# A change to a kernel

A Trainium2 kernel in Tile for eight cores. Each change is traced through the code before it is run; then its result is given, and at the end why.

## The inputs

From the reference program:

~~~python
kernel_name = 'mk_seq_postln_d1_jaxref_r8_e8b795'
~~~

The reference program's inputs, by name, type and shape, before any split over the cores:

~~~text
L0_attn_x: bfloat16 [4, 1024, 128]
L0_attn_Wqa: bfloat16 [128, 64]
L0_attn_Wqb: bfloat16 [64, 128]
L0_attn_Wkva: bfloat16 [128, 32]
L0_attn_Wkvb: bfloat16 [32, 64]
L0_attn_Wout: bfloat16 [128, 128]
L0_attn_bout: bfloat16 [128]
L0_ffn_Wqkv: bfloat16 [6, 128, 3072]
L0_ffn_q_scale: bfloat16 [6, 64]
L0_ffn_k_scale: bfloat16 [6, 64]
L0_ffn_Wo: bfloat16 [6, 1024, 128]
L0_ffn_ln_g: bfloat16 [6, 128]
L0_ffn_ln_b: bfloat16 [6, 128]
L0_ffn_W1: bfloat16 [6, 128, 682]
L0_ffn_b1: bfloat16 [6, 682]
L0_ffn_W2: bfloat16 [6, 341, 128]
L0_ffn_b2: bfloat16 [6, 128]
~~~

## The kernel

This version passes the check below. Parts that the changes do not touch are left out, as marked.

~~~python
import numpy as np
import ml_dtypes
import concourse.bass as bass
from concourse import mybir
bf = mybir.dt.bfloat16
f32 = mybir.dt.float32
AF = mybir.ActivationFunctionType
ALU = mybir.AluOpType
AX = mybir.AxisListType
PSUM = bass.MemoryType.PSUM
NEG = -30000.0
DEPTH = 6
def input_shard_spec():
    return {
        "L0_attn_x": (("core_a", "core_b"), None, None),
        "L0_attn_Wqb": (None, "hbm"),
        "L0_attn_Wkvb": (None, "hbm"),
        "L0_attn_Wout": ("hbm", None),
    }
def _bf(a):
    return np.ascontiguousarray(np.asarray(a, np.float32).astype(ml_dtypes.bfloat16))
def _tables():
# ... lines 23 to 31 left out
    base = (2 * j + 0.4 * 64) / (1.4 * 64)
    def rot(theta, sc=1.0):
        m = np.zeros((128, 128))
        for hp in range(2):
            a = 64 * hp + j
            b = a + 32
            m[a, a] = np.cos(theta) * sc
            m[b, a] = -np.sin(theta) * sc
            m[b, b] = np.cos(theta) * sc
            m[a, b] = np.sin(theta) * sc
        return m
    R = np.zeros((128, 64, 128))
# ... lines 44 to 48 left out
    b4 = np.tile(base, 4)[:, None]
# ... lines 50 to 81 left out
def kernel(tc, ins, outs):
    nc = tc.nc
    T = {k: nc.inline_tensor(v, name="tab_" + k) for k, v in _tables().items()}
    pid = nc.partition_id()
    half = pid % 2
    pair = (pid // 2) * 2
    X = ins["L0_attn_x"]
    out = outs[0]
    from contextlib import ExitStack
    with ExitStack() as st:
        cp = st.enter_context(tc.tile_pool(name="const", bufs=1))
        wp = st.enter_context(tc.tile_pool(name="work", bufs=2))
        sp = st.enter_context(tc.tile_pool(name="state", bufs=1))
        lp_ = st.enter_context(tc.tile_pool(name="layer", bufs=2))
        pbig = st.enter_context(tc.tile_pool(name="pbig", bufs=3, space=PSUM))
        psml = st.enter_context(tc.tile_pool(name="psml", bufs=2, space=PSUM))
        def big(shape=(128, 1024), dt=f32):
            return pbig.tile(list(shape), dt, tag="big", name="big")
        def small(shape, dt=f32):
            return psml.tile(list(shape), dt, tag="small", name="small")
        def ctile(name, shape, dt=bf, src=None, eng=None):
            t = cp.tile(list(shape), dt, name=name)
            if src is not None:
                (eng or nc.sync).dma_start(out=t[:], in_=src)
            return t
        xB = cp.tile([128, 8, 128], bf, name="xB")
        nc.sync.dma_start(out=xB[:], in_=X[0].rearrange("(c p) d -> p c d", p=128))
        ident = ctile("ident", (128, 128), src=T["ident"][:, :], eng=nc.scalar)
        WA = cp.tile([128, 96], bf, name="WA")
        nc.scalar.dma_start(out=WA[:, 0:64], in_=ins["L0_attn_Wqa"][:, :])
        nc.scalar.dma_start(out=WA[:, 64:96], in_=ins["L0_attn_Wkva"][:, :])
        WB = cp.tile([96, 64], bf, name="WB")
# ... lines 114 to 119 left out
        prow = cp.tile([31, 128], bf, name="prow")
# ... lines 121 to 123 left out
        for i, nm in ((18, "L0_ffn_q_scale"), (24, "L0_ffn_k_scale")):
# ... lines 125 to 127 left out
        qsb = cp.tile([128, 12, 64], bf, name="qsb")
# ... lines 129 to 137 left out
        mask0 = cp.tile([128, 64], bf, name="mask0")
        nc.sync.dma_start(out=mask0[:], in_=T["mask2"][bass.ds(half, 1)].rearrange("o p f -> (o p) f"))
        flag = cp.tile([128, 1], f32, name="flag")
        nc.sync.dma_start(out=flag[:], in_=T["flag"][bass.ds(half, 1)].rearrange("o p f -> (o p) f"))
        Wl, Wol, W1l, W1g, W2l = {}, {}, {}, {}, {}
        b1r = cp.tile([6, DEPTH, 128], bf, name="b1r")
        nc.gpsimd.memset(b1r[:], 0.0)
        R = ctile("R", (128, 64, 128))
        M = ctile("M", (128, 128))
        sqk = ctile("sqk", (128, 2, 64), f32)
        def load_layer(l):
            w = lp_.tile([128, 3072], bf, tag="Wqkv", name="Wqkv")
            wo = lp_.tile([128, 8, 128], bf, tag="Wo", name="Wo")
            w1 = lp_.tile([128, 6, 128], bf, tag="W1", name="W1")
            w2 = lp_.tile([128, 3, 128], bf, tag="W2", name="W2")
            Wl[l], Wol[l], W1l[l], W2l[l] = w, wo, w1, w2
            W1g[l] = lp_.tile([128, 6, 128], bf, tag="W1g", name="W1g")
            nc.gpsimd.memset(w1[:, 2, 64:128], 0.0)
            nc.gpsimd.memset(w1[:, 5, 64:128], 0.0)
            nc.gpsimd.memset(w2[64:128, 2, :], 0.0)
            nc.sync.dma_start(out=Wl[l][:], in_=ins["L0_ffn_Wqkv"][l])
            nc.sync.dma_start(out=Wol[l][:], in_=ins["L0_ffn_Wo"][l].rearrange("(t p) d -> p t d", p=128))
            W1 = ins["L0_ffn_W1"][l]
            for hf in range(2):
                o = 341 * hf
                nc.sync.dma_start(out=W1l[l][:, 3 * hf : 3 * hf + 2, :], in_=W1[:, o : o + 256].rearrange("p (i c) -> p i c", i=2))
                nc.sync.dma_start(out=W1l[l][:, 3 * hf + 2, 0:85], in_=W1[:, o + 256 : o + 341])
                b1 = ins["L0_ffn_b1"][l]
                nc.sync.dma_start(out=b1r[3 * hf : 3 * hf + 2, l, :], in_=b1[o : o + 256].rearrange("(i c) -> i c", i=2))
                nc.sync.dma_start(out=b1r[3 * hf + 2 : 3 * hf + 3, l, 0:85], in_=b1[o + 256 : o + 341].unsqueeze(0))
            W2 = ins["L0_ffn_W2"][l]
            nc.sync.dma_start(out=W2l[l][:, 0:2, :], in_=W2[0:256].rearrange("(i p) d -> p i d", p=128))
            nc.sync.dma_start(out=W2l[l][0:85, 2, :], in_=W2[256:341])
# ... lines 171 to 175 left out
        recy = [sp.tile([128, 8, 2, 128], bf, name=f"recy{s}") for s in range(4)]
        rech = [sp.tile([128, 8, 48], bf, name=f"rech{l}") for l in range(DEPTH)]
        recp = [sp.tile([128, 8, 16], bf, name=f"recp{l}") for l in range(DEPTH)]
        recf = [sp.tile([128, 8, 128], bf, name=f"recf{s}") for s in range(4)]
# ... lines 180 to 183 left out
        semof = {id(r): cc.sems[i] for i, r in enumerate(allrec)}
        def bcast(rec, src):
            if len(rec.shape) == 4:
                cc.remote_dma_broadcast_einops(rec[:], src, remote_sem=semof[id(rec)], repeat="R p a f -> S p R a f")
            else:
                cc.remote_dma_broadcast_einops(rec[:], src, remote_sem=semof[id(rec)], repeat="R p f -> S p R f")
            cc.wait_inc(semof[id(rec)], 16, acquire=[rec[:]])
        ppsum = small((128, 31), bf)
        nc.tensor.transpose(ppsum[:], prow[:], ident[0:31, 0:31])
        pc = cp.tile([128, 31], f32, name="pc")
        nc.vector.tensor_copy(pc[:], ppsum[:])
        pcb = cp.tile([128, 31], bf, name="pcb")
        nc.vector.tensor_copy(pcb[:], ppsum[:])
        def clampsmall(t, n):
            m = wp.tile([128, 768], f32, tag="clm", name="clm", bufs=1)
            nc.vector.tensor_tensor(m[:, :n], t, t, ALU.mult)
            nc.vector.tensor_scalar(m[:, :n], m[:, :n], 1e-30, 1e-15, ALU.is_lt, ALU.mult)
            nc.vector.tensor_tensor(t, t, m[:, :n], ALU.add)
        clampsmall(pc[:, 18:30], 12)
        clampsmall(qsb[:].rearrange("p a b -> p (a b)"), 768)
        nw = cp.tile([128, 12], f32, name="nw")
        nc.vector.tensor_tensor(nw[:], pc[:, 18:30], pc[:, 18:30], ALU.mult)
        nc.vector.reciprocal(nw[:], nw[:])
        nsel = cp.tile([128, 12, 2], bf, name="nsel")
        for hp in range(2):
            nc.vector.tensor_scalar(nsel[:, :, hp], nw[:], hsel[:, hp : hp + 1], None, ALU.mult)
        mhalf = cp.tile([128, 128], f32, name="mhalf")
        nc.gpsimd.memset(mhalf[:], -0.5)
        ones = cp.tile([128, 1], bf, name="ones")
        nc.gpsimd.memset(ones[:], 1.0)
        biasT = cp.tile([6, DEPTH, 128], bf, name="biasT")
        def prep_layer(l):
            W = Wl[l]
            for i, o in ((l, 0), (6 + l, 1024)):
                v = W[:, o : o + 1024].rearrange("p (h d) -> p h d", d=64)
                nc.gpsimd.tensor_tensor(v, v, qsb[:, i, :].unsqueeze(1).to_broadcast([128, 16, 64]), ALU.mult)
            bp = small((128, 6))
            for i in range(6):
                nc.tensor.matmul(bp[:, i : i + 1], W1l[l][:, i, :], pcb[:, 6 + l : 7 + l], start=True, stop=True)
            bs = wp.tile([128, 6], bf, tag="bs", name="bs")
            nc.vector.tensor_copy(bs[:], bp[:])
            bt = small((6, 128), bf)
            nc.tensor.transpose(bt[:], bs[:], ident[:])
            nc.vector.tensor_tensor(biasT[:, l, :], bt[:], b1r[:, l, :], ALU.add)
            nc.gpsimd.tensor_scalar(
                W1g[l][:].rearrange("p a b -> p (a b)"), W1l[l][:].rearrange("p a b -> p (a b)"), pc[:, l : l + 1], None, ALU.mult
            )
        WQ = cp.tile([96, 80], bf, name="WQ")
        WR = cp.tile([96, 80], bf, name="WR")
# ... lines 233 to 237 left out
        WV = cp.tile([96, 16], bf, name="WV")
# ... lines 239 to 243 left out
        xT = cp.tile([128, 8, 128], bf, name="xT")
# ... lines 245 to 252 left out
        AT = cp.tile([96, 1024], bf, name="AT")
        nc.scalar.activation(AT[:], ap_[:], AF.Copy)
        qkp = big((80, 1024))
        qkr = big((80, 1024))
        for i in range(2):
            nc.tensor.matmul(qkp[:, 512 * i : 512 * i + 512], WQ[:], AT[:, 512 * i : 512 * i + 512], start=True, stop=True)
            nc.tensor.matmul(qkr[:, 512 * i : 512 * i + 512], WR[:], AT[:, 512 * i : 512 * i + 512], start=True, stop=True)
        t1 = cp.tile([80, 1024], bf, name="t1")
        t2 = cp.tile([80, 1024], bf, name="t2")
        qk = cp.tile([80, 1024], bf, name="qk")
        nc.vector.tensor_tensor(t1[:], qkp[:], ropec[:], ALU.mult)
        nc.vector.tensor_tensor(t2[:], qkr[:], ropes[:], ALU.mult)
        nc.vector.tensor_tensor(qk[:], t1[:], t2[:], ALU.add)
        KZ = cp.tile([64, 4, 1024], bf, name="KZ")
        nc.gpsimd.memset(KZ[:], 0.0)
        for g in range(2):
            for a in range(4):
                r = 32 * g + 8 * a
                (nc.sync if a % 2 else nc.scalar).dma_start(out=KZ[r : r + 8, a, :], in_=qk[64 + 8 * g : 72 + 8 * g, :])
        Vx = cp.tile([128, 8, 2, 9], bf, name="Vx")
        nc.vector.memset(Vx[:], 1.0)
        vps = small((128, 8, 16))
        for c in range(8):
            nc.tensor.matmul(vps[:, c, :], AT[64:96, 128 * c : 128 * c + 128], WV[64:96, :], start=True, stop=True)
        nc.vector.tensor_copy(Vx[:, :, :, 0:8], vps[:].rearrange("p c (g d) -> p c g d", g=2))
        linv1 = sp.tile([128, 8, 8], f32, name="linv1")
        ymsg = [sp.tile([128, 2, 128], bf, name=f"ymsg{s}") for s in range(4)]
        for s in (3, 0, 1, 2):
            for hf in range(2):
                c = s + 4 * hf
                O = small((128, 8, 9))
                for kc in range(c + 1):
                    S = big((128, 2, 4, 128))
                    diag = kc == c
                    if diag:
                        for g in range(2):
                            nc.tensor.matmul(
                                S[:, g], ident[:], causal[:].unsqueeze(1).to_broadcast([128, 4, 128]),
                                start=True, stop=False, skip_group_check=True,
                            )
                    for a in range(4):
                        for g in range(2):
                            nc.tensor.matmul(
                                S[:, g, a, :], KZ[32 * g : 32 * g + 32, a, 128 * kc : 128 * kc + 128],
                                qk[32 * g : 32 * g + 32, 128 * c : 128 * c + 128],
                                start=not diag, stop=True, skip_group_check=True,
                            )
                    PT = wp.tile([128, 8, 128], bf, tag="PT2", name="PT1", bufs=3)
# ... lines 301 to 309 left out
                at = wp.tile([128, 64], bf, tag="at1", name="at1")
# ... lines 311 to 316 left out
                ats = wp.tile([64, 128], bf, tag="ats1", name="ats1")
# ... lines 318 to 324 left out
        def layernorm(out_ap, xc):
            xcs = wp.tile([128, 128], f32, tag="xcs", name="xcs")
            nc.scalar.activation(xcs[:], xc[:], AF.Copy)
            sq = wp.tile([128, 128], bf, tag="fsq", name="fsq")
            nc.scalar.activation(sq[:], xc[:], AF.Square)
            vp = small((128, 1))
            nc.tensor.matmul(vp[:], sq[:], meanm[:, 0:1], start=True, stop=True)
            v = wp.tile([128, 1], f32, tag="rv", name="rv")
            nc.vector.tensor_scalar(v[:], vp[:], 1e-5, None, ALU.add)
            r = wp.tile([128, 1], f32, tag="rr", name="rr")
            nc.gpsimd.tensor_tensor(r[:], v[:], mhalf[:, 0:1], ALU.pow)
            rB = small((128, 128))
            nc.tensor.transpose(rB[:], r[:].to_broadcast([128, 128]), identf[:])
            nc.vector.tensor_tensor(out_ap, xcs[:], rB[:], ALU.mult)
        x1 = [sp.tile([128, 128], f32, name=f"x1_{s}") for s in range(4)]
        def first_ln(s):
            y = wp.tile([128, 128], f32, tag="y1", name="y1")
            a = recy[s][:, bass.ds(pair, 1), bass.ds(half, 1), :].rearrange("p a b f -> p (a b f)")
            b = recy[s][:, bass.ds(pair + 1, 1), bass.ds(half, 1), :].rearrange("p a b f -> p (a b f)")
            nc.vector.tensor_tensor(y[:], a, b, ALU.add)
            z = wp.tile([128, 128], f32, tag="z1", name="z1")
            xo = xT[:, bass.ds(half * 4 + s, 1), :].rearrange("p a f -> p (a f)")
            nc.vector.scalar_tensor_tensor(z[:], y[:], pc[:, 30:31], xo, ALU.add, ALU.add)
            zc = small((128, 128))
            nc.tensor.matmul(zc[:], cenf[:], z[:], start=True, stop=True)
            layernorm(x1[s][:], zc)
        def make_xs(x, xs):
            nc.gpsimd.tensor_copy(xs[0:64, 0:128], x[0:64, :])
            nc.gpsimd.tensor_copy(xs[64:128, 1:129], x[64:128, :])
        xs_cur = [None] * 4
        def new_xs(s, tag):
            t = wp.tile([128, 129], bf, tag=f"{tag}{s}", name=f"{tag}{s}", bufs=2)
            return t
        first_done = {}
        def layer_input(l, s, x):
            xs = new_xs(s, "xsa")
            make_xs(x, xs)
            xs_cur[s] = xs
            if s == 3:
                nc.gpsimd.memset(xs[0:64, 128:129], 0.0)
                m = wp.tile([128, 48], bf, tag="hmsg", name="hmsg", bufs=2)
                nc.gpsimd.memset(m[:], 0.0)
                nc.gpsimd.tensor_copy(m[:, 0:33], xs[:, 96:129])
                bcast(rech[l], m[:])
        xcur = list(x1)
        for s in (3, 0, 1, 2):
            first_ln(s)
            layer_input(0, s, x1[s])
        linv2 = sp.tile([128, DEPTH * 4, 16], bf, name="linv2")
        def qk_norm_rot(l, xs_ap, n, rows, halo):
            W = Wl[l]
            qn = wp.tile([128, 1 if halo else 2, 8, n], bf, tag=f"qn_{n}", name="qn", bufs=1 if halo else 2)
            sqs = {}
            q1s = {}
            for nm, o in (("k", 1024),) if halo else (("q", 0), ("k", 1024)):
                ps = big((128, 8, n)) if n == 128 else small((128, 8, n))
                for t in range(8):
                    nc.tensor.matmul(ps[:, t, :], W[:, o + 128 * t : o + 128 * t + 128], xs_ap, start=True, stop=True)
                q1 = wp.tile([128, 8, n], bf, tag=f"{nm}1_{n}", name=f"{nm}1")
                nc.scalar.activation(q1[:], ps[:], AF.Copy)
                sq = wp.tile([128, 8, n], bf, tag=f"{nm}sq_{n}", name=f"{nm}sq")
                eng = nc.vector if nm == "q" else nc.gpsimd
                eng.tensor_tensor(sq[:], q1[:], q1[:], ALU.mult)
                q1s[nm], sqs[nm] = q1, sq
            n2 = small((n, 32))
            c0 = 16 if halo else 0
            for nm in sqs:
                i0 = 0 if nm == "q" else 16
                pi = l if nm == "q" else 6 + l
                for t in range(8):
                    nc.tensor.matmul(n2[:, i0 + 2 * t : i0 + 2 * t + 2], sqs[nm][:, t, :], nsel[:, pi, :], start=True, stop=True)
            nv = wp.tile([n, 32], f32, tag=f"nv{n}", name="nv")
            nc.vector.tensor_scalar(nv[:, c0:32], n2[:, c0:32], 1e-24, None, ALU.max)
            ln = wp.tile([n, 32], f32, tag=f"ln{n}", name="ln")
            nc.scalar.activation(ln[:, c0:32], nv[:, c0:32], AF.Ln)
            rb = wp.tile([n, 32], bf, tag=f"rb{n}", name="rb")
            nc.scalar.activation(rb[:, c0:32], ln[:, c0:32], AF.Exp, scale=-0.5)
            for nm in sqs:
                i0 = 0 if nm == "q" else 16
                rp = small((128, 8, n), bf)
                for t in range(8):
                    for hp in range(2):
                        i1 = i0 + 2 * t + hp
                        nc.tensor.transpose(
                            rp[64 * hp : 64 * hp + 64, t, :], rb[:, i1 : i1 + 1].to_broadcast([n, 64]), ident[0:n, 0:n],
                            tile_position=(0, 64 * hp),
                        )
                nc.vector.tensor_tensor(qn[:, 1 if nm == "k" and not halo else 0], q1s[nm][:], rp[:], ALU.mult)
            return qn
        def rotate(qn):
            src = qn[:].rearrange("p a t (b i) -> p (a t b) i", i=64)
            o = wp.tile([128, 2, 8, 128], bf, tag="qkr", name="qkr")
            dst = o[:].rearrange("p a t (b hh i) -> p a (t b) hh i", b=2, hh=2)
            for hh in range(2):
                ps = big((128, 32, 32))
                for i in range(32):
                    nc.tensor.matmul(
                        ps[:, i, :], R[:, 32 * hh + i, :], src[:, :, 32 * hh + i], start=True, stop=True, skip_group_check=True
                    )
                nc.vector.tensor_tensor(
                    dst[:, :, :, hh, :], ps[:].rearrange("p i (a tb) -> p a tb i", a=2),
                    sqk[:, :, 32 * hh : 32 * hh + 32].unsqueeze(2).to_broadcast([128, 2, 16, 32]), ALU.mult,
                )
            return o
        def rotate_halo(kn):
            ps = small((128, 32, 8))
            for i in range(32):
                nc.tensor.matmul(ps[:, i, :], R[:, 32 + i, :], kn[:, :, i], start=True, stop=True, skip_group_check=True)
            o = wp.tile([128, 8, 32], bf, tag="kh", name="kh", bufs=1)
            nc.vector.tensor_tensor(
                o[:], ps[:].rearrange("p i t -> p t i"), sqk[:, 1, 32:64].unsqueeze(1).to_broadcast([128, 8, 32]), ALU.mult
            )
            return o
        prev = {}
        def attention(l, s, x):
            W = Wl[l]
            VY = wp.tile([128, 1024], bf, tag="VY", name="VY")
            xs = xs_cur[s]
            if s == 0:
                hx = wp.tile([128, 48], bf, tag="hx", name="hx")
                hsrc = rech[l][:, bass.ds(pair, 1), :].rearrange("p a f -> p (a f)")
                nc.vector.tensor_scalar(hx[:], hsrc, flag[:, 0:1], None, ALU.mult)
                nc.gpsimd.tensor_copy(xs[64:128, 0:1], hx[64:128, 32:33])
                h = qk_norm_rot(l, hx[:, 0:32], 32, 32, True)
                kh = rotate_halo(h[:, 0])
                kp = small((128, 8, 32))
                nc.tensor.matmul(kp[:], M[:], kh[:], start=True, stop=True)
                kpv = wp.tile([128, 8, 32], bf, tag="kpvh", name="kpvh")
                nc.scalar.activation(kpv[:], kp[:], AF.Copy)
                prev["kp"] = kpv[:]
                vh = big((32, 1024))
                for i in range(2):
                    nc.tensor.matmul(vh[:, 512 * i : 512 * i + 512], hx[:, 0:32], W[:, 2048 + 512 * i : 2560 + 512 * i], start=True, stop=True)
                nc.scalar.activation(VY[0:32, :], vh[:], AF.Copy)
            else:
                nc.gpsimd.tensor_copy(xs[64:128, 0:1], xs_cur[s - 1][64:128, 128:129])
                nc.sync.dma_start(out=VY[0:32, :], in_=prev["V"][96:128, :])
            xa = xs[:, 0:128]
            vps_ = big()
            for i in range(2):
                nc.tensor.matmul(vps_[:, 512 * i : 512 * i + 512], xa, W[:, 2048 + 512 * i : 2560 + 512 * i], start=True, stop=True)
            V = wp.tile([128, 1024], bf, tag="V", name="V", bufs=3)
            nc.scalar.activation(V[:], vps_[:], AF.Copy)
            nc.sync.dma_start(out=VY[32:128, :], in_=V[0:96, :])
            qkn = qk_norm_rot(l, xa, 128, 128, False)
            qkr = rotate(qkn)
            q, k = qkr[:, 0], qkr[:, 1]
            kpp = small((128, 8, 2, 32))
            nc.tensor.matmul(
                kpp[:], M[:], k.rearrange("p t (b two i) -> p t b two i", two=2, i=32)[:, :, :, 1, :], start=True, stop=True
            )
            kp = wp.tile([128, 8, 2, 32], bf, tag="kp", name="kp", bufs=3)
            nc.scalar.activation(kp[:], kpp[:], AF.Copy)
            S = big((128, 2, 8, 2, 32))
            mk = mask0 if s == 0 else mask
            for hp in range(2):
                nc.tensor.matmul(
                    S[:, hp].rearrange("p t r i -> p t (r i)"), ident[:], mk[:].unsqueeze(1).to_broadcast([128, 8, 64]),
                    start=True, stop=False, skip_group_check=True,
                )
            kpold = prev["kp"]
            for t in range(8):
                for hp in range(2):
                    pr = slice(64 * hp, 64 * hp + 64)
                    def kb(b):
                        return k[pr, t, 32 * b : 32 * b + 32]
                    lx = [kb(0), kb(1), kb(2), kb(3)]
                    qx = [1, 1, 3, 3]
                    ly = [kpold[pr, t, :], kb(0), kp[pr, t, 0, :], kb(2)]
                    qy = [0, 0, 2, 2]
                    for r, (ls, qs) in enumerate(((lx, qx), (ly, qy))):
                        for b in range(4):
                            nc.tensor.matmul(
                                S[32 * b : 32 * b + 32, hp, t, r, :], ls[b], q[pr, t, 32 * qs[b] : 32 * qs[b] + 32],
                                start=False, stop=True, skip_group_check=True, tile_position=(64 * hp, 32 * b),
                            )
            prev["kp"] = kp[:, :, 1, :]
            prev["V"] = V
            PT = wp.tile([128, 2, 8, 2, 32], bf, tag="PT2", name="PT2", bufs=3)
            nc.scalar.activation(PT[:].rearrange("p a b c d -> p (a b c d)"), S[:].rearrange("p a b c d -> p (a b c d)"), AF.Exp, scale=8.0)
            O = big((128, 2, 8, 2, 32))
            lpA = small((128, 16))
            lpB = small((128, 16))
            for t in range(8):
                for hp in range(2):
                    for qb in range(4):
                        rt = qb // 2
                        rows = slice(64 * rt, 64 * rt + 64)
                        reg = 0 if qb % 2 else 1
                        vt = V if qb % 2 else VY
                        h = 2 * t + hp
                        nc.tensor.matmul(
                            O[64 * hp : 64 * hp + 64, rt, t, qb % 2, :], vt[rows, 64 * h : 64 * h + 64], PT[rows, hp, t, reg, :],
                            start=True, stop=True, skip_group_check=True, tile_position=(64 * rt, 64 * hp),
                        )
            for t in range(8):
                for hp in range(2):
                    for qb in range(4):
                        rt = qb // 2
                        rows = slice(64 * rt, 64 * rt + 64)
                        reg = 0 if qb % 2 else 1
                        h = 2 * t + hp
                        lp = lpB if rt else lpA
                        nc.tensor.matmul(
                            lp[32 * qb : 32 * qb + 32, h : h + 1], PT[rows, hp, t, reg, :], ones[rows, :],
                            start=True, stop=True, skip_group_check=True, tile_position=(64 * rt, 32 * qb),
                        )
            li = linv2[:, 4 * l + s, :]
# ... lines 533 to 535 left out
            osb = wp.tile([128, 8, 2, 64], bf, tag="osb", name="osb")
            nc.scalar.activation(
                osb[:].rearrange("p t r i -> p r t i"), O[:].rearrange("p r t b i -> p r t (b i)"), AF.Copy
            )
            lb = small((128, 8, 128), bf)
            for t in range(8):
                for hp in range(2):
                    nc.tensor.transpose(
                        lb[64 * hp : 64 * hp + 64, t, :], li[:, 2 * t + hp : 2 * t + hp + 1].to_broadcast([128, 64]), ident[:],
                        tile_position=(0, 64 * hp),
                    )
            aT = wp.tile([128, 8, 128], bf, tag="aT", name="aT")
            nc.vector.tensor_tensor(aT[:], osb[:].rearrange("p t r i -> p t (r i)"), lb[:], ALU.mult)
            yp = small((128, 128))
            for t in range(8):
                nc.tensor.matmul(yp[:], Wol[l][:, t, :], aT[:, t, :], start=(t == 0), stop=(t == 7))
            xm = wp.tile([128, 128], f32, tag=f"xm{s}", name="xm")
            nc.vector.tensor_tensor(xm[:], yp[:], x[:], ALU.add)
            return xm
        xs2 = [None] * 4
        def ffn_input(l, s, xm):
            xs = new_xs(s, "xsf")
            xs2[s] = xs
            make_xs(xm, xs)
            if s == 3:
                m = wp.tile([128, 16], bf, tag="pmsg", name="pmsg")
                nc.gpsimd.memset(m[:], 0.0)
                nc.gpsimd.tensor_copy(m[64:128, 0:1], xs[64:128, 128:129])
                bcast(recp[l], m[:])
        def ffn(l, s, xm):
            xs = xs2[s]
            if s == 0:
                hsrc = recp[l][64:128, bass.ds(pair, 1), 0:1].rearrange("p a f -> p (a f)")
                nc.vector.tensor_scalar(xs[64:128, 0:1], hsrc, flag[64:128, 0:1], None, ALU.mult)
            else:
                nc.gpsimd.tensor_copy(xs[64:128, 0:1], xs2[s - 1][64:128, 128:129])
            xc = small((128, 128))
            nc.tensor.matmul(xc[:], cen[:], xs[:, 0:128], start=True, stop=True)
            xn = wp.tile([128, 128], bf, tag="xn", name="xn")
            layernorm(xn[:], xc)
            hg = big((128, 8, 128))
            nc.tensor.matmul(hg[:, 0:4, :], biasT[:, l, :], onehot[:, 0:512], start=True, stop=False, skip_group_check=True)
            nc.tensor.matmul(hg[:, 4:6, :], biasT[:, l, :], onehot[:, 512:768], start=True, stop=False, skip_group_check=True)
            for i in range(6):
                nc.tensor.matmul(hg[:, i, :], W1g[l][:, i, :], xn[:], start=False, stop=True, skip_group_check=True)
            gl = wp.tile([128, 3, 128], bf, tag="gl", name="gl")
            nc.scalar.activation(gl[:], hg[:, 3:6, :], AF.Gelu)
            hT = wp.tile([128, 3, 128], bf, tag="hT", name="hT")
            nc.vector.tensor_tensor(hT[:], hg[:, 0:3, :], gl[:], ALU.mult)
            fp = small((128, 128))
            for i in range(3):
                nc.tensor.matmul(fp[:], W2l[l][:, i, :], hT[:, i, :], start=(i == 0), stop=(i == 2))
            xo = wp.tile([128, 128], f32, tag=f"xo{s}", name="xo")
            nc.vector.scalar_tensor_tensor(xo[:], fp[:], pc[:, 12 + l : 13 + l], xm[:], ALU.add, ALU.add)
            return xo
        def final(s, x):
            z = wp.tile([128, 128], f32, tag="z1", name="z1")
            nc.vector.tensor_tensor(z[:], x[:], x1[s][:], ALU.add)
            zc = small((128, 128))
            nc.tensor.matmul(zc[:], z[:], cenf[:], start=True, stop=True)
            v = wp.tile([128, 1], f32, tag="fv", name="fv")
            sq = wp.tile([128, 128], bf, tag="fsq", name="fsq")
            nc.scalar.activation(sq[:], zc[:], AF.Square, accum_out=v[:])
            v2 = wp.tile([128, 1], f32, tag="fv2", name="fv2")
            nc.vector.tensor_scalar(v2[:], v[:], 1.0 / 128, 1e-5, ALU.mult, ALU.add)
            r = wp.tile([128, 1], f32, tag="fr", name="fr")
            nc.gpsimd.tensor_tensor(r[:], v2[:], mhalf[:, 0:1], ALU.pow)
            ob = wp.tile([128, 128], bf, tag="ob", name="ob")
            nc.vector.tensor_scalar(ob[:], zc[:], r[:, 0:1], None, ALU.mult)
            bcast(recf[s], ob[:])
            o4 = out.rearrange("b (hf c p) d -> c p (b hf) d", hf=2, p=128)
            nc.sync.dma_start(out=o4[s], in_=recf[s][:])
        for l in range(DEPTH):
            if 0 < l < DEPTH - 1:
                load_layer(l + 1)
            xms = [None] * 4
            for s in range(4):
                xms[s] = attention(l, s, xcur[s])
                ffn_input(l, s, xms[s])
            if l + 1 < DEPTH:
                prep_layer(l + 1)
            for s in range(4):
                xcur[s] = ffn(l, s, xms[s])
                if l + 1 < DEPTH:
                    layer_input(l + 1, s, xcur[s])
                else:
                    final(s, xcur[s])
~~~

## The check

Each version is built for the chip and then run in the instruction-level simulator with its race detector on. The run must end, and the outputs must be finite and agree with the reference within bounds. A version can fail by a data race, a semaphore race, a deadlock, NaN or inf, wrong values, a read of memory that it has not written, or a refusal by the build. The simulator fills memory that was never written with NaN and refuses most reads of bytes that still belong to an earlier tile. Tile gives a tile its slot at its first write; tiles of one tag take their slots in the order in which the code first writes them, while other ready work may be reordered; a deadlock over slots is found when the kernel is built.

## Change 1, to the kernel above

~~~diff
--- before.py
+++ after.py
@@ -277,7 +277,7 @@
         nc.vector.tensor_copy(Vx[:, :, :, 0:8], vps[:].rearrange("p c (g d) -> p c g d", g=2))
         linv1 = sp.tile([128, 8, 8], f32, name="linv1")
         ymsg = [sp.tile([128, 2, 128], bf, name=f"ymsg{s}") for s in range(4)]
-        for s in (3, 0, 1, 2):
+        for s in (3, 2, 1, 0):
             for hf in range(2):
                 c = s + 4 * hf
                 O = small((128, 8, 9))
@@ -351,14 +351,19 @@
         def make_xs(x, xs):
             nc.gpsimd.tensor_copy(xs[0:64, 0:128], x[0:64, :])
             nc.gpsimd.tensor_copy(xs[64:128, 1:129], x[64:128, :])
-        xs_cur = [None] * 4
-        def new_xs(s, tag):
-            t = wp.tile([128, 129], bf, tag=f"{tag}{s}", name=f"{tag}{s}", bufs=2)
-            return t
-        first_done = {}
-        def layer_input(l, s, x):
-            xs = new_xs(s, "xsa")
-            make_xs(x, xs)
+        xs_cur = {}
+        xs2 = {}
+        xcur = list(x1)
+        xms = {}
+        I32 = mybir.dt.int32
+        def nosync(ins, prev):
+            tc.add_manual_dep(
+                ins.ins, prev.ins.name,
+                mybir.DependencyInfo(mybir.DependencyClass.NoSync, mybir.DependencyReason.DATA), reason="table order",
+            )
+        def layer_input(l, s):
+            xs = wp.tile([128, 129], bf, tag=f"xsa{s}", name=f"xsa{s}", bufs=2)
+            make_xs(xcur[s], xs)
             xs_cur[s] = xs
             if s == 3:
                 nc.gpsimd.memset(xs[0:64, 128:129], 0.0)
@@ -366,56 +371,120 @@
                 nc.gpsimd.memset(m[:], 0.0)
                 nc.gpsimd.tensor_copy(m[:, 0:33], xs[:, 96:129])
                 bcast(rech[l], m[:])
-        xcur = list(x1)
-        for s in (3, 0, 1, 2):
-            first_ln(s)
-            layer_input(0, s, x1[s])
         linv2 = sp.tile([128, DEPTH * 4, 16], bf, name="linv2")
-        def qk_norm_rot(l, xs_ap, n, rows, halo):
+        def rsqrt_norm(n2, n, c0):
+            nv = wp.tile([n, 32], f32, tag=f"nv{n}", name="nv")
+            x = nv[:, c0:32]
+            nc.vector.tensor_scalar(x, n2[:, c0:32], 1e-24, None, ALU.max)
+            it = wp.tile([n, 32], I32, tag=f"it{n}", name="it")
+            nc.vector.tensor_scalar(it[:, c0:32], x.bitcast(I32), 1, -1, ALU.logical_shift_right, ALU.bitwise_xor)
+            iy = wp.tile([n, 32], I32, tag=f"iy{n}", name="iy")
+            nc.vector.tensor_scalar(iy[:, c0:32], it[:, c0:32], 1.0, float(0x5F3759E0), ALU.mult, ALU.add)
+            y = iy[:, c0:32].bitcast(f32)
+            h = wp.tile([n, 32], f32, tag=f"nh{n}", name="nh")
+            t = wp.tile([n, 32], f32, tag=f"nt{n}", name="nt")
+            hh, tt = h[:, c0:32], t[:, c0:32]
+            nc.gpsimd.tensor_tensor(hh, y, y, ALU.mult)
+            nc.gpsimd.tensor_tensor(hh, hh, x, ALU.mult)
+            nc.gpsimd.tensor_scalar(tt, hh, 0.375, -1.25, ALU.mult, ALU.add)
+            nc.gpsimd.tensor_tensor(tt, tt, hh, ALU.mult)
+            rb = wp.tile([n, 32], bf, tag=f"rb{n}", name="rb")
+            nc.vector.scalar_tensor_tensor(rb[:, c0:32], tt, 1.875, y, ALU.add, ALU.mult)
+            return rb
+        def norm_weights(n2, sq, i0, pi):
+            for t in range(8):
+                nc.tensor.matmul(n2[:, i0 + 2 * t : i0 + 2 * t + 2], sq[:, t, :], nsel[:, pi, :], start=True, stop=True)
+        def bcast_norm(rb, i0, n):
+            rp = small((128, 8, n), bf)
+            for t in range(8):
+                for hp in range(2):
+                    i1 = i0 + 2 * t + hp
+                    nc.tensor.transpose(
+                        rp[64 * hp : 64 * hp + 64, t, :], rb[:, i1 : i1 + 1].to_broadcast([n, 64]), ident[0:n, 0:n],
+                        tile_position=(0, 64 * hp),
+                    )
+            return rp
+        P = {}
+        def g_halo(l):
             W = Wl[l]
-            qn = wp.tile([128, 1 if halo else 2, 8, n], bf, tag=f"qn_{n}", name="qn", bufs=1 if halo else 2)
-            sqs = {}
-            q1s = {}
-            for nm, o in (("k", 1024),) if halo else (("q", 0), ("k", 1024)):
-                ps = big((128, 8, n)) if n == 128 else small((128, 8, n))
+            VY = P["VY", 0]
+            hx = wp.tile([128, 48], bf, tag="hx", name="hx", bufs=1)
+            hsrc = rech[l][:, bass.ds(pair, 1), :].rearrange("p a f -> p (a f)")
+            nc.vector.tensor_scalar(hx[:], hsrc, flag[:, 0:1], None, ALU.mult)
+            nc.gpsimd.tensor_copy(xs_cur[0][64:128, 0:1], hx[64:128, 32:33])
+            ps = small((128, 8, 32))
+            for t in range(8):
+                nc.tensor.matmul(ps[:, t, :], W[:, 1024 + 128 * t : 1152 + 128 * t], hx[:, 0:32], start=True, stop=True)
+            k1 = wp.tile([128, 8, 32], bf, tag="hk1", name="hk1", bufs=1)
+            nc.scalar.activation(k1[:], ps[:], AF.Copy)
+            sq = wp.tile([128, 8, 32], bf, tag="hsq", name="hsq", bufs=1)
+            nc.gpsimd.tensor_tensor(sq[:], k1[:], k1[:], ALU.mult)
+            yield
+            n2 = small((32, 32))
+            norm_weights(n2, sq, 16, 6 + l)
+            rb = rsqrt_norm(n2, 32, 16)
+            vh = big((32, 1024))
+            for i in range(2):
+                nc.tensor.matmul(
+                    vh[:, 512 * i : 512 * i + 512], hx[:, 0:32], W[:, 2048 + 512 * i : 2560 + 512 * i], start=True, stop=True
+                )
+            nc.scalar.activation(VY[0:32, :], vh[:], AF.Copy)
+            yield
+            rp = bcast_norm(rb, 16, 32)
+            kn = wp.tile([128, 8, 32], bf, tag="hkn", name="hkn", bufs=1)
+            nc.vector.tensor_tensor(kn[:], k1[:], rp[:], ALU.mult)
+            ps = small((128, 32, 8))
+            for i in range(32):
+                nc.tensor.matmul(ps[:, i, :], R[:, 32 + i, :], kn[:, :, i], start=True, stop=True, skip_group_check=True)
+            kh = wp.tile([128, 8, 32], bf, tag="kh", name="kh", bufs=1)
+            nc.vector.tensor_tensor(
+                kh[:], ps[:].rearrange("p i t -> p t i"), sqk[:, 1, 32:64].unsqueeze(1).to_broadcast([128, 8, 32]), ALU.mult
+            )
+            yield
+            kp = small((128, 8, 32))
+            nc.tensor.matmul(kp[:], M[:], kh[:], start=True, stop=True)
+            kpv = wp.tile([128, 8, 32], bf, tag="kpvh", name="kpvh", bufs=1)
+            nc.scalar.activation(kpv[:], kp[:], AF.Copy)
+            P["kold", 0] = kpv[:]
+        def g_proj(l, s):
+            W = Wl[l]
+            xs = xs_cur[s]
+            if s > 0:
+                nc.gpsimd.tensor_copy(xs[64:128, 0:1], xs_cur[s - 1][64:128, 128:129])
+            xa = xs[:, 0:128]
+            q1s, sqs = [], []
+            for nm, o in (("q", 0), ("k", 1024)):
+                ps = big((128, 8, 128))
                 for t in range(8):
-                    nc.tensor.matmul(ps[:, t, :], W[:, o + 128 * t : o + 128 * t + 128], xs_ap, start=True, stop=True)
-                q1 = wp.tile([128, 8, n], bf, tag=f"{nm}1_{n}", name=f"{nm}1")
+                    nc.tensor.matmul(ps[:, t, :], W[:, o + 128 * t : o + 128 * t + 128], xa, start=True, stop=True)
+                q1 = wp.tile([128, 8, 128], bf, tag=f"{nm}1", name=f"{nm}1")
                 nc.scalar.activation(q1[:], ps[:], AF.Copy)
-                sq = wp.tile([128, 8, n], bf, tag=f"{nm}sq_{n}", name=f"{nm}sq")
-                eng = nc.vector if nm == "q" else nc.gpsimd
-                eng.tensor_tensor(sq[:], q1[:], q1[:], ALU.mult)
-                q1s[nm], sqs[nm] = q1, sq
-            n2 = small((n, 32))
-            c0 = 16 if halo else 0
-            for nm in sqs:
-                i0 = 0 if nm == "q" else 16
-                pi = l if nm == "q" else 6 + l
-                for t in range(8):
-                    nc.tensor.matmul(n2[:, i0 + 2 * t : i0 + 2 * t + 2], sqs[nm][:, t, :], nsel[:, pi, :], start=True, stop=True)
-            nv = wp.tile([n, 32], f32, tag=f"nv{n}", name="nv")
-            nc.vector.tensor_scalar(nv[:, c0:32], n2[:, c0:32], 1e-24, None, ALU.max)
-            ln = wp.tile([n, 32], f32, tag=f"ln{n}", name="ln")
-            nc.scalar.activation(ln[:, c0:32], nv[:, c0:32], AF.Ln)
-            rb = wp.tile([n, 32], bf, tag=f"rb{n}", name="rb")
-            nc.scalar.activation(rb[:, c0:32], ln[:, c0:32], AF.Exp, scale=-0.5)
-            for nm in sqs:
-                i0 = 0 if nm == "q" else 16
-                rp = small((128, 8, n), bf)
-                for t in range(8):
-                    for hp in range(2):
-                        i1 = i0 + 2 * t + hp
-                        nc.tensor.transpose(
-                            rp[64 * hp : 64 * hp + 64, t, :], rb[:, i1 : i1 + 1].to_broadcast([n, 64]), ident[0:n, 0:n],
-                            tile_position=(0, 64 * hp),
-                        )
-                nc.vector.tensor_tensor(qn[:, 1 if nm == "k" and not halo else 0], q1s[nm][:], rp[:], ALU.mult)
-            return qn
-        def rotate(qn):
+                sq = wp.tile([128, 8, 128], bf, tag=f"{nm}sq", name=f"{nm}sq")
+                (nc.vector if nm == "q" else nc.gpsimd).tensor_tensor(sq[:], q1[:], q1[:], ALU.mult)
+                q1s.append(q1), sqs.append(sq)
+            yield
+            vp = big()
+            for i in range(2):
+                nc.tensor.matmul(vp[:, 512 * i : 512 * i + 512], xa, W[:, 2048 + 512 * i : 2560 + 512 * i], start=True, stop=True)
+            V = wp.tile([128, 1024], bf, tag="V", name="V", bufs=3)
+            nc.scalar.activation(V[:], vp[:], AF.Copy)
+            VY = wp.tile([128, 1024], bf, tag="VY", name="VY", bufs=2)
+            nc.sync.dma_start(out=VY[32:128, :], in_=V[0:96, :])
+            P["V", s], P["VY", s] = V, VY
+            n2 = small((128, 32))
+            norm_weights(n2, sqs[0], 0, l)
+            norm_weights(n2, sqs[1], 16, 6 + l)
+            rb = rsqrt_norm(n2, 128, 0)
+            yield
+            qn = wp.tile([128, 2, 8, 128], bf, tag="qn", name="qn")
+            for i in range(2):
+                rp = bcast_norm(rb, 16 * i, 128)
+                nc.vector.tensor_tensor(qn[:, i], q1s[i][:], rp[:], ALU.mult)
+            yield
             src = qn[:].rearrange("p a t (b i) -> p (a t b) i", i=64)
             o = wp.tile([128, 2, 8, 128], bf, tag="qkr", name="qkr")
             dst = o[:].rearrange("p a t (b hh i) -> p a (t b) hh i", b=2, hh=2)
-            for hh in range(2):
+            for hh in (1, 0):
                 ps = big((128, 32, 32))
                 for i in range(32):
                     nc.tensor.matmul(
@@ -425,56 +494,23 @@
                     dst[:, :, :, hh, :], ps[:].rearrange("p i (a tb) -> p a tb i", a=2),
                     sqk[:, :, 32 * hh : 32 * hh + 32].unsqueeze(2).to_broadcast([128, 2, 16, 32]), ALU.mult,
                 )
-            return o
-        def rotate_halo(kn):
-            ps = small((128, 32, 8))
-            for i in range(32):
-                nc.tensor.matmul(ps[:, i, :], R[:, 32 + i, :], kn[:, :, i], start=True, stop=True, skip_group_check=True)
-            o = wp.tile([128, 8, 32], bf, tag="kh", name="kh", bufs=1)
-            nc.vector.tensor_tensor(
-                o[:], ps[:].rearrange("p i t -> p t i"), sqk[:, 1, 32:64].unsqueeze(1).to_broadcast([128, 8, 32]), ALU.mult
-            )
-            return o
-        prev = {}
-        def attention(l, s, x):
-            W = Wl[l]
-            VY = wp.tile([128, 1024], bf, tag="VY", name="VY")
-            xs = xs_cur[s]
-            if s == 0:
-                hx = wp.tile([128, 48], bf, tag="hx", name="hx")
-                hsrc = rech[l][:, bass.ds(pair, 1), :].rearrange("p a f -> p (a f)")
-                nc.vector.tensor_scalar(hx[:], hsrc, flag[:, 0:1], None, ALU.mult)
-                nc.gpsimd.tensor_copy(xs[64:128, 0:1], hx[64:128, 32:33])
-                h = qk_norm_rot(l, hx[:, 0:32], 32, 32, True)
-                kh = rotate_halo(h[:, 0])
-                kp = small((128, 8, 32))
-                nc.tensor.matmul(kp[:], M[:], kh[:], start=True, stop=True)
-                kpv = wp.tile([128, 8, 32], bf, tag="kpvh", name="kpvh")
-                nc.scalar.activation(kpv[:], kp[:], AF.Copy)
-                prev["kp"] = kpv[:]
-                vh = big((32, 1024))
-                for i in range(2):
-                    nc.tensor.matmul(vh[:, 512 * i : 512 * i + 512], hx[:, 0:32], W[:, 2048 + 512 * i : 2560 + 512 * i], start=True, stop=True)
-                nc.scalar.activation(VY[0:32, :], vh[:], AF.Copy)
-            else:
-                nc.gpsimd.tensor_copy(xs[64:128, 0:1], xs_cur[s - 1][64:128, 128:129])
-                nc.sync.dma_start(out=VY[0:32, :], in_=prev["V"][96:128, :])
-            xa = xs[:, 0:128]
-            vps_ = big()
-            for i in range(2):
-                nc.tensor.matmul(vps_[:, 512 * i : 512 * i + 512], xa, W[:, 2048 + 512 * i : 2560 + 512 * i], start=True, stop=True)
-            V = wp.tile([128, 1024], bf, tag="V", name="V", bufs=3)
-            nc.scalar.activation(V[:], vps_[:], AF.Copy)
-            nc.sync.dma_start(out=VY[32:128, :], in_=V[0:96, :])
-            qkn = qk_norm_rot(l, xa, 128, 128, False)
-            qkr = rotate(qkn)
-            q, k = qkr[:, 0], qkr[:, 1]
+            P["qk", s] = o
+            yield
             kpp = small((128, 8, 2, 32))
             nc.tensor.matmul(
-                kpp[:], M[:], k.rearrange("p t (b two i) -> p t b two i", two=2, i=32)[:, :, :, 1, :], start=True, stop=True
+                kpp[:], M[:], o[:, 1].rearrange("p t (b two i) -> p t b two i", two=2, i=32)[:, :, :, 1, :], start=True, stop=True
             )
             kp = wp.tile([128, 8, 2, 32], bf, tag="kp", name="kp", bufs=3)
             nc.scalar.activation(kp[:], kpp[:], AF.Copy)
+            P["kp", s] = kp
+            if s < 3:
+                P["kold", s + 1] = kp[:, :, 1, :]
+                nc.sync.dma_start(out=P["VY", s + 1][0:32, :], in_=V[96:128, :])
+        order = {"gelu": None, "exp": None}
+        def g_attn(l, s):
+            x = xcur[s]
+            V, VY, qkr, kp, kpold = P["V", s], P["VY", s], P["qk", s], P["kp", s], P["kold", s]
+            q, k = qkr[:, 0], qkr[:, 1]
             S = big((128, 2, 8, 2, 32))
             mk = mask0 if s == 0 else mask
             for hp in range(2):
@@ -482,7 +518,6 @@
                     S[:, hp].rearrange("p t r i -> p t (r i)"), ident[:], mk[:].unsqueeze(1).to_broadcast([128, 8, 64]),
                     start=True, stop=False, skip_group_check=True,
                 )
-            kpold = prev["kp"]
             for t in range(8):
                 for hp in range(2):
                     pr = slice(64 * hp, 64 * hp + 64)
@@ -498,10 +533,14 @@
                                 S[32 * b : 32 * b + 32, hp, t, r, :], ls[b], q[pr, t, 32 * qs[b] : 32 * qs[b] + 32],
                                 start=False, stop=True, skip_group_check=True, tile_position=(64 * hp, 32 * b),
                             )
-            prev["kp"] = kp[:, :, 1, :]
-            prev["V"] = V
             PT = wp.tile([128, 2, 8, 2, 32], bf, tag="PT2", name="PT2", bufs=3)
-            nc.scalar.activation(PT[:].rearrange("p a b c d -> p (a b c d)"), S[:].rearrange("p a b c d -> p (a b c d)"), AF.Exp, scale=8.0)
+            e = nc.scalar.activation(
+                PT[:].rearrange("p a b c d -> p (a b c d)"), S[:].rearrange("p a b c d -> p (a b c d)"), AF.Exp, scale=8.0
+            )
+            if s == 3 and order["gelu"] is not None:
+                nosync(e, order["gelu"])
+            order["exp"] = e
+            yield
             O = big((128, 2, 8, 2, 32))
             lpA = small((128, 16))
             lpB = small((128, 16))
@@ -537,6 +576,7 @@
             nc.scalar.activation(
                 osb[:].rearrange("p t r i -> p r t i"), O[:].rearrange("p r t b i -> p r t (b i)"), AF.Copy
             )
+            yield
             lb = small((128, 8, 128), bf)
             for t in range(8):
                 for hp in range(2):
@@ -551,10 +591,8 @@
                 nc.tensor.matmul(yp[:], Wol[l][:, t, :], aT[:, t, :], start=(t == 0), stop=(t == 7))
             xm = wp.tile([128, 128], f32, tag=f"xm{s}", name="xm")
             nc.vector.tensor_tensor(xm[:], yp[:], x[:], ALU.add)
-            return xm
-        xs2 = [None] * 4
-        def ffn_input(l, s, xm):
-            xs = new_xs(s, "xsf")
+            xms[s] = xm
+            xs = wp.tile([128, 129], bf, tag=f"xsf{s}", name=f"xsf{s}", bufs=2)
             xs2[s] = xs
             make_xs(xm, xs)
             if s == 3:
@@ -562,8 +600,8 @@
                 nc.gpsimd.memset(m[:], 0.0)
                 nc.gpsimd.tensor_copy(m[64:128, 0:1], xs[64:128, 128:129])
                 bcast(recp[l], m[:])
-        def ffn(l, s, xm):
-            xs = xs2[s]
+        def g_ffn(l, s):
+            xm, xs = xms[s], xs2[s]
             if s == 0:
                 hsrc = recp[l][64:128, bass.ds(pair, 1), 0:1].rearrange("p a f -> p (a f)")
                 nc.vector.tensor_scalar(xs[64:128, 0:1], hsrc, flag[64:128, 0:1], None, ALU.mult)
@@ -571,23 +609,33 @@
                 nc.gpsimd.tensor_copy(xs[64:128, 0:1], xs2[s - 1][64:128, 128:129])
             xc = small((128, 128))
             nc.tensor.matmul(xc[:], cen[:], xs[:, 0:128], start=True, stop=True)
-            xn = wp.tile([128, 128], bf, tag="xn", name="xn")
+            xn = wp.tile([128, 128], bf, tag="xn", name="xn", bufs=3)
             layernorm(xn[:], xc)
+            yield
             hg = big((128, 8, 128))
             nc.tensor.matmul(hg[:, 0:4, :], biasT[:, l, :], onehot[:, 0:512], start=True, stop=False, skip_group_check=True)
             nc.tensor.matmul(hg[:, 4:6, :], biasT[:, l, :], onehot[:, 512:768], start=True, stop=False, skip_group_check=True)
             for i in range(6):
                 nc.tensor.matmul(hg[:, i, :], W1g[l][:, i, :], xn[:], start=False, stop=True, skip_group_check=True)
             gl = wp.tile([128, 3, 128], bf, tag="gl", name="gl")
-            nc.scalar.activation(gl[:], hg[:, 3:6, :], AF.Gelu)
+            g = nc.scalar.activation(gl[:], hg[:, 3:6, :], AF.Gelu)
+            if s == 3:
+                nosync(g, order["exp"])
+            order["gelu"] = g
             hT = wp.tile([128, 3, 128], bf, tag="hT", name="hT")
             nc.vector.tensor_tensor(hT[:], hg[:, 0:3, :], gl[:], ALU.mult)
+            yield
             fp = small((128, 128))
             for i in range(3):
                 nc.tensor.matmul(fp[:], W2l[l][:, i, :], hT[:, i, :], start=(i == 0), stop=(i == 2))
             xo = wp.tile([128, 128], f32, tag=f"xo{s}", name="xo")
             nc.vector.scalar_tensor_tensor(xo[:], fp[:], pc[:, 12 + l : 13 + l], xm[:], ALU.add, ALU.add)
-            return xo
+            xcur[s] = xo
+            if l + 1 < DEPTH:
+                layer_input(l + 1, s)
+            else:
+                yield
+                final(s, xo)
         def final(s, x):
             z = wp.tile([128, 128], f32, tag="z1", name="z1")
             nc.vector.tensor_tensor(z[:], x[:], x1[s][:], ALU.add)
@@ -605,18 +653,31 @@
             bcast(recf[s], ob[:])
             o4 = out.rearrange("b (hf c p) d -> c p (b hf) d", hf=2, p=128)
             nc.sync.dma_start(out=o4[s], in_=recf[s][:])
+        for s in (3, 2, 1, 0):
+            first_ln(s)
+            layer_input(0, s)
+        plan = []
+        def put(t, f):
+            plan.append((t, len(plan), f))
+        def steps(mk, times):
+            box = []
+            def run():
+                if not box:
+                    box.append(mk())
+                next(box[0], None)
+            for t in times:
+                put(t, run)
         for l in range(DEPTH):
+            b = 23 * l
             if 0 < l < DEPTH - 1:
-                load_layer(l + 1)
-            xms = [None] * 4
-            for s in range(4):
-                xms[s] = attention(l, s, xcur[s])
-                ffn_input(l, s, xms[s])
+                put(b - 0.5, lambda l=l: load_layer(l + 1))
             if l + 1 < DEPTH:
-                prep_layer(l + 1)
-            for s in range(4):
-                xcur[s] = ffn(l, s, xms[s])
-                if l + 1 < DEPTH:
-                    layer_input(l + 1, s, xcur[s])
-                else:
-                    final(s, xcur[s])
+                put(b + 16.5, lambda l=l: prep_layer(l + 1))
+            steps(lambda l=l: g_halo(l), [b + 12.2, b + 13.2, b + 14.2, b + 15.2])
+            for j in range(4):
+                s = 3 - j
+                steps(lambda l=l, s=s: g_proj(l, s), [b + 3 * j + i + (0.3 if j == 3 else 0) for i in range(5)])
+                steps(lambda l=l, s=s: g_attn(l, s), [b + 3 * j + 8 + i for i in range(3)])
+                steps(lambda l=l, s=s: g_ffn(l, s), [b + 3 * j + 14, b + 3 * j + 18, b + 3 * j + 19, b + 3 * j + 20])
+        for _, _, f in sorted(plan, key=lambda z: (z[0], z[1])):
+            f()
~~~

### Trace

1. Hunks in order.
 - The first-attention loop runs `(3, 2, 1, 0)`, touching `ymsg`, `recy` and PSUM tags `small`/`big`.
 - `xs_cur`, `xs2` and `xms` become dicts; `nosync` is added; `layer_input` takes `xcur[s]`.
 - `rsqrt_norm` replaces Ln/Exp by integer and polynomial work, with new tags `it`, `iy`, `nh`, `nt`.
 - `qk_norm_rot`, `rotate` and `attention` become the generators `g_halo`, `g_proj` and `g_attn`, exchanging tiles through `P`. The tags `VY`, `V`, `qkr`, `kp` and `xsa` stay.
 - `ffn` becomes `g_ffn`, and `xn` gets 3 slots.
 - The driver becomes a sorted `plan` with 23 ticks a layer.

2. First loop order. Each s fills its own `recy[s]`, and `first_ln(s)` runs in a later loop that reads `recy[s]` and writes `x1[s]`. The omitted lines 301-324 hold the send and are not guessed at. The s iterations share only rotating tags, so `recy = [... for s in range(4)]` keeps them apart.

3. `rsqrt_norm`. `x.bitcast(I32)` views a 4-byte tile as 4-byte, in SBUF. Shift by 1 and then xor with -1 gives -(i>>1)-1; both are bit operations. Then `ALU.mult` by 1.0 and add 0x5F3759E0 run in fp32 (the Trainium skill says VectorE integer arithmetic is exact only below 2^24). Values near 2^30 round by about 64 units, a relative error near 1e-5 in y, far below bf16. With h = x·y², the result y(1.875 - 1.25h + 0.375h²) is the third-order correction for x^-1/2: at h = 1 the factor is 1.0. GpSimd operands `h`, `t`, `nv` and `iy` are SBUF; the PSUM `n2` is read by VectorE. For the halo, c0 = 16 and all columns 16:32 are written before use. No fault here.

4. PSUM slots. `big` has 3 slots of 4096 bytes (two banks) and `small` 2 slots of one bank: 6 + 2 = 8 banks, as before. Every `small` or `big` tile has its printed readers within the step that fills it; `lpA`/`lpB` are consumed in the omitted lines 533-535. No slot is held over a `yield` by a printed line.

5. Keys of `P` in layer 0 (b = 0). `g_proj(0,3)` runs at 0..4, s=2 at 3..7, s=1 at 6..10, s=0 at 9.3..13.3. `VY` is recorded at the second step: 1, 4, 7, 10.3. The DMA into `P["VY", s + 1][0:32, :]` occurs at the fifth step: s=2 at 7 fills VY of 3, s=1 at 10 fills VY of 2, s=0 at 13.3 fills VY of 1. Each key exists then. `g_attn(0,3)` starts at 8 and needs `P["kold", 3]`, set at 7; s=2 at 11 has it from 10; s=1 at 14 from 13.3; s=0 at 17 has `P["kold", 0]` from the halo at 15.2. `g_halo` at 12.2 finds `P["VY", 0]` from 10.3. No key is missing.

6. Could `VY` with two slots lock? VY(1), first written at 7, takes VY(3)'s slot, freed by the O matmuls at 9. Those need the DMA of `g_proj(0,2)` at 7, which comes before VY(1) in code (equal time, lower plan index). None of them needs VY(1). VY(0) at 10.3 waits for VY(2), freed at 12, before the halo's VY copy at 13.2. `qkr`: the third tile at 9 follows S of s=3 at 8. `kp`: the fourth at 13.3 follows S of s=3 and s=2. `V`: the fourth at 10.3 follows 9. No cycle.

7. Who writes column 0 of `xsa` before `xa = xs[:, 0:128]` is read? `make_xs` writes `xs[0:64, 0:128]` and `xs[64:128, 1:129]`, leaving rows 64..127 of column 0 open. For s = 3, 2, 1, `g_proj` begins with the copy from `xs_cur[s - 1][64:128, 128:129]`; all four tiles exist after the `layer_input(0, s)` loop. For s = 0, `if s > 0:` skips that copy. The only other writer is `g_halo`: `nc.gpsimd.tensor_copy(xs_cur[0][64:128, 0:1], hx[64:128, 32:33])`, in its first step.

8. The times of those two. `[b + 12.2, b + 13.2, b + 14.2, b + 15.2]` puts that write at 12.2. For j = 3, `b + 3 * j + i + 0.3` puts the q and k projections at 9.3 and V at 10.3. Sorted, 9.3 and 10.3 come first. Can Tile turn this around? It takes dependences in code order, so the matmuls precede the copy and the copy becomes a write after a read. The old code copied before projecting; that order has been lost.

9. What is read at 9.3? In layer 0 the tile `xsa0` is the first of its own tag, in a pool slot first written by `make_xs`. Rows 64..127 of column 0 are unwritten, 64 bf16 elements. The matmul `ps[:, t, :]` with `xa` contracts all 128 partitions, so the first token's q and k, and its V at 10.3, take the fill value. The layer-0 halo cannot help, whatever the core's `flag`. Layers 2, 4 reuse the slot, again without the write; layer 1 uses the second slot, also fresh.

10. Remaining places. `g_ffn(l,3)` at b+14 reads `xs2[2]`, set at b+13; s=2 at 17 has `xs2[1]` from 16; s=1 at 20 has `xs2[0]` from 19; s=0 takes `recp`, whose broadcast is at b+10. `xs_cur[2]` of the next layer is made at b+23 by `g_ffn`, with a lower plan index than `g_proj(l+1,3)` at the same time. `nosync` edges: the Gelu of s=3 at 18 follows the Exp of s=0 at 17; the next layer's first Exp at 31 follows the last Gelu at 27. Both point forward, so no cycle. `load_layer(l+1)` at b-0.5 waits for `W2` of l-1, last read at b+6; nothing before that reads layer l+1's weights.

11. Weighing: the read in steps 7-9 happens on every core and every schedule, early in layer 0. It would carry NaN onward, but the unwritten read itself comes first. Forecast: failure by a read of never-written bytes of `xs_cur[0][64:128, 0:1]`; NaN downstream is the nearest alternative label.

Verdict before the run: it reads memory that it has not written, or goes out of bounds (chance of passing: 3 in 100).

### Result

The version read memory that it had not written, or went out of bounds.

~~~text
concourse.bass_interp.WorkerFailure: Worker process crashed during simulation: 1 (exit code 1), 2 (exit code 1), 3 (exit code 1), 4 (exit code 1), 5 (exit code 1), 6 (exit code 1), 7 (exit code 1), 8 (exit code 1)
Worker 1 raised RuntimeError: Attempt to read data for sbuf tensor xsa0_1235 (id: 169) accessed memory that's partially uninitialized
(The other workers' errors are in this exception's `raised`, and on stderr.)
~~~

## Trying a fix

Steps 7 to 9 found this fault. The tensor in the message, `xsa0_1235`, is `xs_cur[0]` of tag `xsa0`; rows 64..127 of its column 0 are still open at 9.3 and filled only at 12.2. The halo copy must precede that projection, while `P["VY", 0]` exists only from 10.3, so `g_halo` is split there.

~~~diff
--- before.py
+++ after.py
@@ -408,9 +408,10 @@
         def g_halo(l):
             W = Wl[l]
-            VY = P["VY", 0]
             hx = wp.tile([128, 48], bf, tag="hx", name="hx", bufs=1)
             hsrc = rech[l][:, bass.ds(pair, 1), :].rearrange("p a f -> p (a f)")
             nc.vector.tensor_scalar(hx[:], hsrc, flag[:, 0:1], None, ALU.mult)
             nc.gpsimd.tensor_copy(xs_cur[0][64:128, 0:1], hx[64:128, 32:33])
+            yield
+            VY = P["VY", 0]
             ps = small((128, 8, 32))
             for t in range(8):
@@ -674,5 +675,5 @@
             if l + 1 < DEPTH:
                 put(b + 16.5, lambda l=l: prep_layer(l + 1))
-            steps(lambda l=l: g_halo(l), [b + 12.2, b + 13.2, b + 14.2, b + 15.2])
+            steps(lambda l=l: g_halo(l), [b + 9.2, b + 12.2, b + 13.2, b + 14.2, b + 15.2])
             for j in range(4):
                 s = 3 - j
~~~

At 9.2 the halo copy fills column 0 of the current `xs_cur[0]`, before the reads at 9.3 and 10.3. The generator now has four yields and five times, and `VY` is fetched at 12.2, after its record at 10.3. The one-slot `hx` was last read at 13.2 of the layer before, and no tile is added. A value fault in code that the first failure hid, such as the integer steps of `rsqrt_norm`, remains the main risk. Chance of passing: 83 in 100.

The patched version passed the check.

The run confirms, in the simulator, that the patched version passes; it was not run on a chip. It cures the fault: the halo copy now precedes the projections, and only the halo's first stretch moves, from 12.2 to 9.2. No other place needs mending. `P["VY", 0]` "exists only from 10.3" holds for layer 0; in later layers the key already holds the earlier layer's tile, which fetching it at 12.2 also avoids.

## Why change 1 failed

The deciding rule, from the code and the message, is that a column must be written before its reader in plan order, since Tile takes dependences in code order. Before the change, `attention` made the halo copy into `xs` before it formed `xa`, in one straight body. A chip would be harmed too (not run): the first token is projected with leftover bytes in rows 64 to 127 instead of the halo value.

The trace in hindsight. The forecast was right. Steps 7 to 9 decided it, with the bytes, the two times and the lost order all correct. Step 10 has two false numbers. "`xs_cur[2]` of the next layer is made at b+23": the third `g_ffn` step of s = 2 makes it, at b+3+19 = b+22. It is therefore not made at the same time as `g_proj(l+1,3)`, which starts at b+23, and the earlier time alone orders the two, without the plan index. "last read at b+6": layer l-1 reads `W2` for s = 0 in the third step, at b-23+9+19 = b+5. Neither changes the conclusion. The trace named no second fault. The patched version's pass supports, in the simulator, the closures on `rsqrt_norm`, slots and `nosync` in steps 3, 4, 6 and 10. Step 2 left the omitted send lines open, and step 4 the omitted readers of `lpA` and `lpB`. Step 2's "share only rotating tags" is too wide: the iterations also read the same `KZ` and `qk`, which their order does not affect, and the use of the single tile `linv1` is not printed.

To carry over. When straight code becomes generators run from a time table, list every writer of each tile a step reads, down to single columns, and compare its planned time with the reader's, especially where a special case such as s = 0 gets its column from another generator.
